# Per-tile gather pass (layers 1 and 2): where the wait for gathered rows sits and which tile it names

A Trainium2 kernel in raw Bass, reviewed for correctness before it was run.

## The reference

~~~python
import numpy as np
import jax
import jax.numpy as jnp
def _softmax(x, axis=-1):
    return jax.nn.softmax(x, axis=axis)
def _gelu(x):
    return jax.nn.gelu(x, approximate=True)
def _silu(x):
    return jax.nn.silu(x)
def _sigmoid(x):
    return jax.nn.sigmoid(x)
def _layernorm(x, axis=-1, eps=1e-05):
    m = jnp.mean(x, axis=axis, keepdims=True)
    v = jnp.var(x, axis=axis, keepdims=True)
    return (x - m) / jnp.sqrt(v + eps)
def _scatter_add(tgt, idx, src, axis=0):
    return tgt.at[idx].add(src)
def _segment_sum(src, seg, n):
    return jax.ops.segment_sum(src, seg, n)
kernel_name = 'mk_gnn_preln_d4_gnn_r8_81ebe8'
def setup_inputs(seed: int=0):
    np.random.seed(seed)
    _w = jnp.asarray
    def _rec_inputs():
        import jax
        import jax.numpy as jnp
        _gk = jax.random.key(seed)
        x = -0.000202 + 1 * jax.random.normal(jax.random.fold_in(_gk, 1), (12500, 64), jnp.float32)
        _s = jax.random.randint(jax.random.fold_in(_gk, 2), (100000,), 0, 12500, jnp.int32)
        _d = jax.random.randint(jax.random.fold_in(_gk, 3), (100000,), 0, 12500, jnp.int32)
        _loop = jnp.arange(12500, dtype=jnp.int32)
        src = jnp.concatenate([_s, _d, _loop])
        dst = jnp.concatenate([_d, _s, _loop])
        _o = jnp.argsort(dst, stable=True)
        src = src[_o]
        dst = dst[_o]
        edge_attr_64 = -5.16925e-05 + 1.00005 * jax.random.normal(jax.random.fold_in(_gk, 13), (212500, 64), jnp.float32)
        edge_weight = jax.random.uniform(jax.random.fold_in(_gk, 15), (212500,), jnp.float32, 0.0, 1)
        return (x, src, dst, edge_attr_64, edge_weight)
    x, src, dst, edge_attr_64, edge_weight = _rec_inputs()
    def _L0_gnn_setup():
        import jax, jax.numpy as jnp
        import numpy as np
        N = 12500
        E = 200000
        IN_F = 64
        OUT_F = 64
        BN_EPS = 1e-05
        def _t_o_inv_perm(n):
            idx = np.arange(n)
            p = idx * 4 % n + idx * 4 // n
            inv = np.empty(n, dtype=np.int64)
            inv[p] = idx
            return (p, inv)
        def make_hamilton(weight):
            r, i, j, k = jnp.split(weight, 4, axis=1)
            hamilton = jnp.concatenate([jnp.concatenate([r, -i, -j, -k], axis=1), jnp.concatenate([i, r, -k, j], axis=1), jnp.concatenate([j, k, r, -i], axis=1), jnp.concatenate([k, -j, i, r], axis=1)], axis=0)
            return hamilton
        key = jax.random.key(seed)
        ks = jax.random.split(key, 5)
        x = jax.random.normal(ks[0], (N, IN_F), dtype=jnp.float32)
        edge_row = jax.random.randint(ks[1], (E,), 0, N, dtype=jnp.int64)
        edge_col = jax.random.randint(ks[2], (E,), 0, N, dtype=jnp.int64)
        edge_val = jax.random.uniform(ks[3], (E,), dtype=jnp.float32)
        stdv = np.sqrt(6.0 / (IN_F // 4 + OUT_F))
        weight = jax.random.uniform(ks[4], (IN_F // 4, OUT_F), minval=-stdv, maxval=stdv, dtype=jnp.float32)
        gamma = jnp.ones((OUT_F,), dtype=jnp.float32)
        beta = jnp.zeros((OUT_F,), dtype=jnp.float32)
        return {'x': x, 'edge_row': edge_row, 'edge_col': edge_col, 'edge_val': edge_val, 'weight': weight, 'gamma': gamma, 'beta': beta}
    _L0_gnn_all = _L0_gnn_setup()
    _L0_gnn_in = {k: v for k, v in _L0_gnn_all.items() if k in ('weight', 'gamma', 'beta')}
    del _L0_gnn_all
    def _L1_gnn_setup():
        import jax, jax.numpy as jnp
        import numpy as np
        N_NODES = 12500
        N_EDGES = 156250
        D_IN = 64
        D_OUT = 64
        key = jax.random.key(seed)
        k1, k2, k3, k4 = jax.random.split(key, 4)
        features = jax.random.normal(k1, (N_NODES, D_IN), dtype=jnp.float32)
        limit = float(np.sqrt(6.0 / (D_IN + D_OUT)))
        weight = jax.random.uniform(k2, (D_IN, D_OUT), minval=-limit, maxval=limit, dtype=jnp.float32)
        bias = jnp.zeros((D_OUT,), dtype=jnp.float32)
        src = jax.random.randint(k3, (N_EDGES,), 0, N_NODES, dtype=jnp.int32)
        dst = jax.random.randint(k4, (N_EDGES,), 0, N_NODES, dtype=jnp.int32)
        return {'features': features, 'weight': weight, 'bias': bias, 'src': src, 'dst': dst, 'n_nodes': N_NODES}
    _L1_gnn_all = _L1_gnn_setup()
    _L1_gnn_in = {k: v for k, v in _L1_gnn_all.items() if k in ('weight', 'bias')}
    del _L1_gnn_all
    def _L2_gnn_setup():
        import jax, jax.numpy as jnp
        import numpy as np
        N_NODES = 12500
        N_EDGES = 200000
        D = 64
        key = jax.random.key(seed)
        ks = jax.random.split(key, 7)
        x = jax.random.normal(ks[0], (N_NODES, D), dtype=jnp.float32)
        edge_index = jax.random.randint(ks[1], (2, N_EDGES), 0, N_NODES, dtype=jnp.int64)
        edge_attr = jax.random.normal(ks[2], (N_EDGES, D), dtype=jnp.float32)
        s = 1.0 / np.sqrt(D)
        W1 = jax.random.normal(ks[3], (D, D), dtype=jnp.float32) * s
        b1 = jnp.zeros((D,), dtype=jnp.float32)
        W2 = jax.random.normal(ks[4], (D, D), dtype=jnp.float32) * s
        b2 = jnp.zeros((D,), dtype=jnp.float32)
        return {'x': x, 'edge_index': edge_index, 'edge_attr': edge_attr, 'W1': W1, 'b1': b1, 'W2': W2, 'b2': b2}
    _L2_gnn_all = _L2_gnn_setup()
    _L2_gnn_in = {k: v for k, v in _L2_gnn_all.items() if k in ('W1', 'b1', 'W2', 'b2')}
    del _L2_gnn_all
    def _L3_gnn_setup():
        import jax, jax.numpy as jnp
        import numpy as np
        EPS = 1e-05
        def _bn(h, g, b):
            m = h.mean(axis=0)
            v = ((h - m) ** 2).mean(axis=0)
            return (h - m) * jax.lax.rsqrt(v + EPS) * g + b
        key = jax.random.key(seed)
        ks = jax.random.split(key, 12)
        N, E, G = (6250, 100000, 16)
        Dn = De = Du = Dout = 64
        x = jax.random.normal(ks[0], (N, Dn), jnp.float32)
        edge_index = jax.random.randint(ks[1], (2, E), 0, N, jnp.int64)
        edge_attr = jax.random.normal(ks[2], (E, De), jnp.float32)
        u = jax.random.normal(ks[3], (G, Du), jnp.float32)
        batch = jnp.sort(jax.random.randint(ks[4], (N,), 0, G, jnp.int64))
        s = lambda k, i, o: jax.random.normal(k, (i, o), jnp.float32) * (1.0 / np.sqrt(i))
        return {'x': x, 'edge_index': edge_index, 'edge_attr': edge_attr, 'u': u, 'batch': batch, 'W1a': s(ks[5], Dn + De, Dout), 'g1a': jnp.ones((Dout,)), 'b1a': jnp.zeros((Dout,)), 'W1b': s(ks[6], Dout, Dout), 'g1b': jnp.ones((Dout,)), 'b1b': jnp.zeros((Dout,)), 'W2a': s(ks[7], Dn + Dout + Du, Dout), 'g2a': jnp.ones((Dout,)), 'b2a': jnp.zeros((Dout,)), 'W2b': s(ks[8], Dout, Dout), 'g2b': jnp.ones((Dout,)), 'b2b': jnp.zeros((Dout,))}
    _L3_gnn_all = _L3_gnn_setup()
    _L3_gnn_in = {k: v for k, v in _L3_gnn_all.items() if k in ('u', 'W1a', 'g1a', 'b1a', 'W1b', 'g1b', 'b1b', 'W2a', 'g2a', 'b2a', 'W2b', 'g2b', 'b2b')}
    del _L3_gnn_all
    return {'x': x, 'src': src, 'dst': dst, 'edge_attr_64': edge_attr_64, 'edge_weight': edge_weight, 'L0_gnn_weight': _L0_gnn_in['weight'], 'L0_gnn_gamma': _L0_gnn_in['gamma'], 'L0_gnn_beta': _L0_gnn_in['beta'], 'L1_gnn_weight': _L1_gnn_in['weight'], 'L1_gnn_bias': _L1_gnn_in['bias'], 'L2_gnn_W1': _L2_gnn_in['W1'], 'L2_gnn_b1': _L2_gnn_in['b1'], 'L2_gnn_W2': _L2_gnn_in['W2'], 'L2_gnn_b2': _L2_gnn_in['b2'], 'L3_gnn_u': _L3_gnn_in['u'], 'L3_gnn_W1a': _L3_gnn_in['W1a'], 'L3_gnn_g1a': _L3_gnn_in['g1a'], 'L3_gnn_b1a': _L3_gnn_in['b1a'], 'L3_gnn_W1b': _L3_gnn_in['W1b'], 'L3_gnn_g1b': _L3_gnn_in['g1b'], 'L3_gnn_b1b': _L3_gnn_in['b1b'], 'L3_gnn_W2a': _L3_gnn_in['W2a'], 'L3_gnn_g2a': _L3_gnn_in['g2a'], 'L3_gnn_b2a': _L3_gnn_in['b2a'], 'L3_gnn_W2b': _L3_gnn_in['W2b'], 'L3_gnn_g2b': _L3_gnn_in['g2b'], 'L3_gnn_b2b': _L3_gnn_in['b2b']}
def reference(x, src, dst, edge_attr_64, edge_weight, L0_gnn_weight, L0_gnn_gamma, L0_gnn_beta, L1_gnn_weight, L1_gnn_bias, L2_gnn_W1, L2_gnn_b1, L2_gnn_W2, L2_gnn_b2, L3_gnn_u, L3_gnn_W1a, L3_gnn_g1a, L3_gnn_b1a, L3_gnn_W1b, L3_gnn_g1b, L3_gnn_b1b, L3_gnn_W2a, L3_gnn_g2a, L3_gnn_b2a, L3_gnn_W2b, L3_gnn_g2b, L3_gnn_b2b):
    import jax
    import jax.numpy as jnp
    def _L0_gnn_ref(x, edge_row, edge_col, edge_val, weight, gamma, beta):
        import jax, jax.numpy as jnp
        import numpy as np
        N = 12500
        E = 200000
        IN_F = 64
        OUT_F = 64
        BN_EPS = 1e-05
        def _t_o_inv_perm(n):
            idx = np.arange(n)
            p = idx * 4 % n + idx * 4 // n
            inv = np.empty(n, dtype=np.int64)
            inv[p] = idx
            return (p, inv)
        def make_hamilton(weight):
            r, i, j, k = jnp.split(weight, 4, axis=1)
            hamilton = jnp.concatenate([jnp.concatenate([r, -i, -j, -k], axis=1), jnp.concatenate([i, r, -k, j], axis=1), jnp.concatenate([j, k, r, -i], axis=1), jnp.concatenate([k, -j, i, r], axis=1)], axis=0)
            return hamilton
        n_in = x.shape[1]
        n_out = weight.shape[1]
        hamilton = make_hamilton(weight)
        _, inv_in = _t_o_inv_perm(n_in)
        _, inv_out = _t_o_inv_perm(n_out)
        hamilton = hamilton[inv_in][:, inv_out]
        support = x @ hamilton
        msg = edge_val[:, None] * support[edge_col]
        out = jax.ops.segment_sum(msg, edge_row, num_segments=x.shape[0])
        mean = jnp.mean(out, axis=0)
        var = jnp.mean((out - mean) ** 2, axis=0)
        y = gamma * (out - mean) * jax.lax.rsqrt(var + BN_EPS) + beta
        return jnp.tanh(y)
    def _L1_gnn_ref(features, weight, bias, src, dst, n_nodes):
        import jax, jax.numpy as jnp
        import numpy as np
        N_NODES = 12500
        N_EDGES = 156250
        D_IN = 64
        D_OUT = 64
        ones_e = jnp.ones(src.shape[0], dtype=features.dtype)
        deg_out = jnp.maximum(jax.ops.segment_sum(ones_e, src, num_segments=n_nodes), 1.0)
        deg_in = jnp.maximum(jax.ops.segment_sum(ones_e, dst, num_segments=n_nodes), 1.0)
        h = features * (deg_out ** (-0.5))[:, None] @ weight
        rst = jax.ops.segment_sum(h[src], dst, num_segments=n_nodes)
        rst = rst * (deg_in ** (-0.5))[:, None] + bias
        return rst
    def _L2_gnn_ref(x, edge_index, edge_attr, W1, b1, W2, b2):
        import jax, jax.numpy as jnp
        import numpy as np
        N_NODES = 12500
        N_EDGES = 200000
        D = 64
        src = edge_index[0]
        dst = edge_index[1]
        msg = jax.nn.relu(x[src] + edge_attr)
        agg = jax.ops.segment_sum(msg, dst, num_segments=x.shape[0])
        h = x + agg
        h = jax.nn.relu(h @ W1 + b1)
        return h @ W2 + b2
    def _L3_gnn_ref(x, edge_index, edge_attr, u, batch, W1a, g1a, b1a, W1b, g1b, b1b, W2a, g2a, b2a, W2b, g2b, b2b):
        import jax, jax.numpy as jnp
        import numpy as np
        EPS = 1e-05
        def _bn(h, g, b):
            m = h.mean(axis=0)
            v = ((h - m) ** 2).mean(axis=0)
            return (h - m) * jax.lax.rsqrt(v + EPS) * g + b
        N = x.shape[0]
        row, col = (edge_index[0], edge_index[1])
        h = jnp.concatenate([x[col], edge_attr], axis=1)
        h = jax.nn.relu(_bn(h @ W1a, g1a, b1a))
        h = _bn(h @ W1b, g1b, b1b)
        seg = jax.ops.segment_sum(h, row, num_segments=N)
        cnt = jax.ops.segment_sum(jnp.ones((h.shape[0],), h.dtype), row, num_segments=N)
        agg = seg / jnp.maximum(cnt, 1.0)[:, None]
        h2 = jnp.concatenate([x, agg, u[batch]], axis=1)
        h2 = jax.nn.relu(_bn(h2 @ W2a, g2a, b2a))
        return _bn(h2 @ W2b, g2b, b2b)
    edge_index = jnp.stack([src, dst])
    batch0 = jnp.zeros((12500,), jnp.int32)
    h = jnp.maximum(_layernorm(x, axis=-1), 0.0)
    x = x + _L0_gnn_ref(h, src, dst, edge_weight, L0_gnn_weight, L0_gnn_gamma, L0_gnn_beta)
    h = jnp.maximum(_layernorm(x, axis=-1), 0.0)
    x = x + _L1_gnn_ref(h, L1_gnn_weight, L1_gnn_bias, src, dst, 12500)
    h = jnp.maximum(_layernorm(x, axis=-1), 0.0)
    x = x + _L2_gnn_ref(h, edge_index, edge_attr_64, L2_gnn_W1, L2_gnn_b1, L2_gnn_W2, L2_gnn_b2)
    h = jnp.maximum(_layernorm(x, axis=-1), 0.0)
    x = x + _L3_gnn_ref(h, edge_index, edge_attr_64, L3_gnn_u, batch0, L3_gnn_W1a, L3_gnn_g1a, L3_gnn_b1a, L3_gnn_W1b, L3_gnn_g1b, L3_gnn_b1b, L3_gnn_W2a, L3_gnn_g2a, L3_gnn_b2a, L3_gnn_W2b, L3_gnn_g2b, L3_gnn_b2b)
    return x
_drawn_inputs = setup_inputs
def setup_inputs(seed=0):
    import zlib
    import numpy as np
    out = dict(_drawn_inputs(seed))
    spreads = {'L0_gnn_gamma': (1.0, 0.6),
     'L0_gnn_beta': (0.0, 0.1),
     'L1_gnn_bias': (0.0, 0.1),
     'L2_gnn_b1': (0.0, 0.8),
     'L2_gnn_b2': (0.0, 0.718),
     'L3_gnn_g1a': (1.0, 0.6),
     'L3_gnn_b1a': (0.0, 0.8),
     'L3_gnn_g1b': (1.0, 0.6),
     'L3_gnn_b1b': (0.0, 0.8),
     'L3_gnn_g2a': (1.0, 0.6),
     'L3_gnn_b2a': (0.0, 0.8),
     'L3_gnn_g2b': (1.0, 0.6),
     'L3_gnn_b2b': (0.0, 0.753)}
    factors = {'L3_gnn_u': 8.0}
    for name, (base, spread) in spreads.items():
        noise = np.random.default_rng([zlib.crc32(name.encode()), seed]).standard_normal(out[name].shape)
        drawn = base * np.exp(spread * noise) if base else spread * noise
        out[name] = jnp.asarray(drawn.astype(out[name].dtype))
    for name, factor in factors.items():
        out[name] = (out[name] * factor).astype(out[name].dtype)
    return out
~~~

## The kernel before

This version passed the check below.

Parts that the change does not touch are left out, as marked.

~~~python
from contextlib import ExitStack
import concourse.bass as bass
from concourse import mybir
F32 = mybir.dt.float32
BF16 = mybir.dt.bfloat16
I32 = mybir.dt.int32
I16 = mybir.dt.int16
ALU = mybir.AluOpType
ACT = mybir.ActivationFunctionType
AX = mybir.AxisListType.X
ENG = mybir.EngineType
P = 128
N = 12500
E = 212500
D = 64
NB = -(-N // P)
NP = NB * P
LAST = N - (NB - 1) * P
NT = -(-E // P)
VALID = E - (NT - 1) * P
CH = 16
RING = 128
CHUNKS = RING // CH
UNIT = RING
TP = -(-NT // UNIT) * UNIT
ROUNDS = TP // UNIT
PAD = NP
LAG = 96
KS = TP + LAG
assert NT + NB - 1 <= KS
KC = -(-KS // P)
TS = 1760
assert TS >= E // P + 1 + NB and TS % 160 == 0
TRASH = TS * P
TSS = TS + -(-(TP * P - E) // P)
KT = -(-TS // P)
LEAST = -(-E // P)
BODY = 160
BODIES = TS // BODY
CB = 8
DEEP = 5
NOWHERE = NP - 1
LOW = 1e30
TAIL = 32
LOADS = 48
SLACK = 32
EARLY = SLACK - 4
PAIRS_EARLY = 56
BANK_COUNT = 8
BANK = 512
SPARE = NB + 2
BUCKETS = NB + 1
RW = D + 1
REC = 2 * D + 3
REC_HID, REC_LANE, REC_DST = RW, RW + D, RW + D + 1
Q = NB // 2
GP = 7
GROUPS = Q // GP
EPS = 1e-5
ACT_BUCKETS = 60
BOTH = 2 * SPARE * RW
EXT = 3644
NODE = NB * RW
WEIGHTS = ("hamilton", "l1", "l2a", "l2b", "l3_h", "l3_b", "l3_x", "l3_agg", "l3_out")
VECTORS = ("gamma", "beta", "l2_b1", "l2_b2", "l3_u", "g2a", "b2a", "g2b", "b2b", "scale", "shift")
ROWS = ("l1_bias", "g1a", "b1a", "g1b", "b1b")
class Memory:
    pass
SERIAL = []
def new_semaphore(nc, name):
    SERIAL.append(name)
    return nc.alloc_semaphore(name=f"{name}_{len(SERIAL)}")
def sems(nc, *names):
    return {n: new_semaphore(nc, n) for n in names}
def ring(nc, name, n):
    return [new_semaphore(nc, f"{name}{i}_") for i in range(n)]
def node_rows(ap, lo, hi):
    return ap[lo * P:hi * P, :].rearrange("(b p) f -> p b f", p=P)
def allocate(nc, ctx):
    def sb(name, shape, dt=F32):
        return ctx.enter_context(nc.sbuf_tensor(name, shape, dt))
    def dram(name, shape, dt=F32):
        return nc.dram_tensor(name, shape, dt).ap()
# ... lines 84 to 159 left out
    m.banks = ctx.enter_context(nc.psum_tensor("banks", [P, 8 * 512], F32))
# ... lines 161 to 168 left out
def constants(nc, m):
    with ExitStack() as ctx:
# ... lines 171 to 173 left out
        def _(pool):
# ... lines 175 to 177 left out
            g.iota(m.block_base[:, :], pattern=[[P, SPARE]], base=0, channel_multiplier=0,
                   allow_small_or_imprecise_dtypes=True)
            g.iota(m.block_part[:, :], pattern=[[P, SPARE]], base=0, channel_multiplier=1,
                   allow_small_or_imprecise_dtypes=True)
            pool.wait_ge(s["blank"], 4)
            g.affine_select(out=m.ident[:, :], in_=m.ident[:, :], compare_op=ALU.not_equal, fill=1.0,
                            base=0, pattern=[[-1, P]], channel_multiplier=1)
            g.affine_select(out=m.upto[:, :], in_=m.ones[:, :], compare_op=ALU.is_gt, fill=0.0,
                            base=0, pattern=[[1, P]], channel_multiplier=-1)
            for shift in (-D, 0, D):
                part = g.affine_select(out=m.fold[:, :], in_=m.fold[:, :], compare_op=ALU.not_equal, fill=1.0,
                                       base=shift, pattern=[[-1, P]], channel_multiplier=1)
                part.then_inc(s["iotas"], 1)
                pool.wait_ge(s["iotas"], (shift + D) // D + 1)
# ... lines 192 to 208 left out
def plan_edges(nc, m, a):
    with ExitStack() as ctx:
# ... lines 211 to 213 left out
        sb = lambda name, shape, dt=F32: ctx.enter_context(nc.sbuf_tensor(name, shape, dt))
# ... lines 215 to 224 left out
        bias = sb("bias", [P, BUCKETS])
        base = sb("base", [P, BUCKETS])
        at = lambda n: m.both[:, n * TP:(n + 1) * TP]
        src_i, dst_i, tmp, tmp2, wide, lane_i, junk = (at(n) for n in range(7))
# ... lines 229 to 242 left out
        def _(sp):
# ... lines 244 to 259 left out
            for r in range(3):
                sp.dma_start(m.plan[32 * r:32 * r + 1, :], m.plan_rows[r, :].rearrange("(a k) -> a k", a=1)).then_inc(s["plan_in"], 16)
            sp.wait_ge(s["filled"], 16)
            sp.wait_ge(s["plan_in"], 48)
# ... lines 264 to 281 left out
        def _(pool):
            g = nc.gpsimd
            g.iota(tile_at[:, :], pattern=[[P * P, KT]], base=0, channel_multiplier=P,
                   allow_small_or_imprecise_dtypes=True).then_inc(s["numbers"], 1)
            g.iota(step_no[:, :], pattern=[[P, KC]], base=0, channel_multiplier=1,
                   allow_small_or_imprecise_dtypes=True).then_inc(s["numbers"], 1)
            g.iota(wide, pattern=[[1, TP]], base=0, channel_multiplier=0,
                   allow_small_or_imprecise_dtypes=True).then_inc(s["numbers"], 1)
            pool.wait_ge(s["lane"], 1)
# ... lines 291 to 296 left out
        def _(dve):
# ... lines 298 to 368 left out
            before = m.psum[2][:, 0:BUCKETS]
            v.tensor_scalar(base[:, :], before, float(P), None, ALU.mult).then_inc(s["upto_known"], 1)
            v.tensor_scalar(m.last_tile[:, :], before[:, 1:BUCKETS], -1.0, None, ALU.add).then_inc(s["upto_known"], 1)
            v.tensor_copy(m.tiles_upto[:, :], before[:, 1:BUCKETS])
            dve.wait_ge(s["upto_known"], 2)
            v.tensor_tensor(m.counters[:, 0:NB], m.psum[0][:, 0:NB], base[:, 0:NB], ALU.add).then_inc(s["upto_known"], 1)
            v.tensor_scalar(m.counters[:, NB:BUCKETS], m.psum[0][:, NB:BUCKETS], float(TRASH), None, ALU.add).then_inc(s["upto_known"], 1)
            for c in range(KT):
                dve.wait_ge(s["ended"], c)
                v.tensor_scalar(m.junk[:, 0, 0:NB], base[:, 1:BUCKETS], tile_at[:, c:c + 1], 0.0, ALU.is_le, ALU.add,
                                accum_out=ended[:, c:c + 1]).then_inc(s["ended"], 1)
            dve.wait_ge(s["ended"], KT)
# ... lines 381 to 435 left out
BANKS = ((0, 4), (4, GP))
# ... lines 437 to 445 left out
def in_pairs(engine, units, body, lead=None):
    pairs = units // 2 if lead is None else (units - 1) // 2
    if lead is not None:
        lead(0, 0)
    with engine.Fori(0, pairs) as i:
        for n in range(2):
            if lead is not None:
# ... lines 453 to 463 left out
def node_product(nc, m, sources, weight, put):
    with ExitStack() as ctx:
# ... lines 466 to 477 left out
        def _(pe):
            def turn(i, n):
# ... lines 480 to 482 left out
                for b, (lo, hi) in enumerate(BANKS):
                    for q in range(lo, hi):
                        last = nc.tensor.transpose(m.psum[n % 2 * 2 + b][:, (q - lo) * P:(q - lo + 1) * P],
                                                   m.together[n % 2][:, q * P:(q + 1) * P], m.ident[:, :])
                    last.then_inc(s["turned"], 1)
            def multiply(i, n):
                g = 2 * i + n
                pe.wait_ge(s["put"], two_before(g))
                for b, (lo, hi) in enumerate(BANKS):
                    pe.wait_ge(s["columns"], after(g, b + 1))
                    for q in range(lo, hi):
                        to = m.psum[4 + n * 2 + b][:, (q - lo) * P:(q - lo + 1) * P]
                        last = nc.tensor.matmul(to, m.turned[n][:, q * P:(q + 1) * P], weight[:, :], start=True, stop=True)
                    last.then_inc(s["product"], 1)
            pe.sem_inc(s["columns"], 4)
            pe.sem_inc(s["put"], 4)
# ... lines 499 to 537 left out
def run_values(nc, engine, ap, most):
    _, values = nc.values_load_multi_w_load_instructions(
        ap, engines=(engine,), min_val=0, max_val=most, skip_runtime_bounds_check_because="the plan bounds them")
    return values
def ahead(k, n):
    return k + 1 + n
def group(nc, engine, plan, row, k, most):
    return run_values(nc, engine, plan[32 * row:32 * row + 1, bass.ds(k, 8)], most)
def scatter_by_source(nc, m, a):
    with ExitStack() as ctx:
# ... lines 548 to 559 left out
        def _(sp):
# ... lines 561 to 567 left out
            def both(i, c):
                sp.wait_ge(s["onehot"], i * RING + (c + CHUNKS - 1) * CH + 1 + EARLY)
                settle(sp)
                rows(i + 1, c)
# ... lines 572 to 582 left out
            for r, to in enumerate((m.sorted_block, m.sorted_bank[0:1, :])):
                sp.dma_start(to[:, 0:KT * P], m.plan_rows[3 + r, 0:KT * P].rearrange("(a k) -> a k", a=1)).then_inc(s["rows_back"], 16)
            with sp.Fori(0, ROUNDS - 1) as i:
                for c in range(CHUNKS):
                    both(i, c)
            for c in range(CHUNKS - 2):
                both(ROUNDS - 1, c)
            for c in range(CHUNKS):
                sp.wait_ge(rows_in[c], 16 * (ROUNDS + (1 if c < CHUNKS - 2 else 0)))
            sp.wait_ge(s["rows_back"], 32)
        @block.vector
        def _(dve):
# ... lines 595 to 599 left out
            v.sem_inc(s["cleared"], half)
            v.sem_inc(s["placed"], LAG + EARLY)
            v.sem_inc(s["counted"], LAG + EARLY + 1)
            v.sem_inc(s["idx"], 2)
            v.sem_inc(s["onehot"], EARLY)
            v.sem_inc(s["z_added"], SLACK)
            def beats(i, first, rank):
                blocks, slots = {}, {}
                def place(j):
                    t = i * RING + j
                    dve.wait_ge(s["counted"], t + LAG + EARLY + 1)
                    if j % CH == 0:
                        dve.wait_ge(s["idx"], i * CHUNKS + j // CH + 1)
# ... lines 613 to 615 left out
                def count(j):
                    t = i * RING + j
                    dve.wait_ge(s["placed"], t + LAG + EARLY + 1)
                    v.scalar_tensor_tensor(m.counters[:, :], m.iota_row[:, 0:BUCKETS], m.bucket[:, bass.ds(t, 1)],
                                           m.counters[:, :], ALU.is_equal, ALU.add).then_inc(s["counted"], 1)
# ... lines 621 to 631 left out
                def match(j):
                    k = i * RING + LAG + j
                    if (LAG + j) % 8 == 0:
                        for to, row, most in ((blocks, 0, SPARE - 1), (slots, 2, RING - 1)):
                            to.update(enumerate(group(nc, ENG.DVE, m.plan, row, k, most), j))
                    if (LAG + j) % CH == 0:
                        c = (LAG + j) // CH
                        dve.wait_ge(rows_in[c % CHUNKS], i * 16 + c // CHUNKS * 16 + 16)
                    dve.wait_ge(s["z"], ahead(k - 4, SLACK))
                    v.tensor_scalar(m.onehot[:, j % 4, :], m.row_ring[:, bass.ds(slots[j] * P, P)],
                                    m.block_part[:, bass.ds(blocks[j], 1)], None, ALU.is_equal).then_inc(s["onehot"], 1)
                def add(j):
                    k = i * RING + LAG + j
                    dve.wait_ge(s["z"], ahead(k, SLACK))
                    dve.wait_ge(s["z_added"], k + SLACK)
                    dve.wait_ge(s["cleared"], i * half + LAG // 2 + (j + 2) // 2)
# ... lines 648 to 660 left out
            beats(-1, RING - LAG, False)
            with dve.Fori(0, ROUNDS) as i:
                beats(i, 0, True)
            v.sem_inc(s["z_added"], 1)
        @block.tensor
        def _(pe):
            pe.sem_inc(s["z"], SLACK)
            def beats(i, first, with_pairs):
                blocks = {}
                for j in range(first, RING):
                    k = i * RING + LAG + j
                    if (LAG + j) % 8 == 0:
                        blocks.update(enumerate(group(nc, ENG.PE, m.plan, 0, k, SPARE - 1), j))
                    if with_pairs and j % 2 == 0:
                        q, n = i * half + j // 2, j // 2
# ... lines 676 to 679 left out
                        nc.tensor.matmul(m.psum[4 + n % 4][:, 0:P], m.pair_ring[c % 2][:, n % 8 * P:(n % 8 + 1) * P],
                                         m.w_pair[:, :], start=True, stop=True).then_inc(s["hid"], 1)
                    pe.wait_ge(s["onehot"], ahead(k, EARLY))
                    pe.wait_ge(s["z_added"], ahead(k - 4, SLACK))
                    nc.tensor.matmul(m.psum[j % 4][:, 0:D], m.onehot[:, j % 4, :], m.support[:, bass.ds(blocks[j] * D, D)],
                                     start=True, stop=True).then_inc(s["z"], 1)
            beats(-1, RING - LAG, False)
            with pe.Fori(0, ROUNDS) as i:
                beats(i, 0, True)
        @block.scalar
        def _(act):
# ... lines 691 to 712 left out
            for b in range(NB):
                if b % 8 == 0:
                    last = run_values(nc, ENG.Activation, m.last_tile[0:1, b:min(b + 8, NB)], TS - 1)
                act.dma_start(sorted_tiles[:, bass.ds(last[b % 8], 1), :], m.blank_record[:, :].unsqueeze(1)).then_inc(s["filled"], 16)
            pairs(0, first=True)
            with act.Fori(1, ROUNDS) as i:
                pairs(i)
        @block.gpsimd
        def _(pool):
            pool.wait_ge(s["filled"], 16 * NB)
            with pool.Fori(0, ROUNDS) as i:
                for j in range(RING):
                    slot = j % (2 * CH)
# ... lines 726 to 734 left out
def sum_by_source(nc, m, sums):
    with ExitStack() as ctx:
# ... lines 737 to 751 left out
        def _(sp):
            sp.dma_start(m.dst, m.dst_kept).then_inc(s["dst_in"], 16)
            with sp.Fori(0, BODIES) as i:
                for c in range(chunks):
                    n = i * chunks + c
                    sp.wait_ge(s["summed"], n * CB + CB)
                    settle(sp)
                    sp.dma_start(m.rings[:, c % DEEP * CB * REC:(c % DEEP + 1) * CB * REC],
                                 records[:, bass.ds(i * (BODY * REC) + c * (CB * REC), CB * REC)]).then_inc(rec_in[c % DEEP], 16)
                    last = bounded_values(nc, ENG.SP, m.sorted_block[:, bass.ds(n * CB + CB - 1, 1)], NB)[0]
                    sp.wait_ge(s["evacuated"], last + 1)
                    sp.sem_inc(s["room"], CB)
            sp.wait_ge(s["dst_in"], 16)
        @block.vector
        def _(dve):
# ... lines 767 to 770 left out
            v.sem_inc(s["evacuated"], BANK_COUNT)
            with dve.Fori(0, BODIES) as i:
                for c in range(chunks):
                    n = i * chunks + c
# ... lines 775 to 783 left out
        def _(pe):
            pe.sem_inc(s["summed"], early)
            with pe.Fori(0, BODIES) as i:
                for c in range(chunks):
                    n = i * chunks + c
                    banks = run_values(nc, ENG.PE, m.sorted_bank[0:1, bass.ds(n * CB, CB)], (BANK_COUNT - 1) * BANK)
                    pe.wait_ge(s["room"], n * CB + CB)
                    pe.wait_ge(s["onehot"], n + 1)
# ... lines 792 to 799 left out
        def _(act):
            a = nc.scalar
            act.sem_inc(s["whole"], BANK_COUNT)
            for b in range(NB):
                if b % 8 == 0:
                    ends = bounded_values(nc, ENG.Activation, m.tiles_upto[0:1, b:min(b + 8, NB)], TS)
                act.wait_ge(s["summed"], ends[b % 8] + early)
                act.wait_ge(s["whole"], b + 1)
# ... lines 808 to 823 left out
def gather_by_tile(nc, m, a, layer):
    with ExitStack() as ctx:
        s = sems(nc, "blank", "onehot", "summed", "added", "sum", "message", "taken", "grammed", "gram_done")
        gathered = ring(nc, "gathered", 32)
        idx_in = ring(nc, "idx_in", CHUNKS)
        attr_in = ring(nc, "attr_in", CHUNKS if layer == 2 else 2)
        block = ctx.enter_context(nc.Block())
        GRAM = 4
        plan, targets, index = m.plan, m.dst, m.src_index
        stride = D if layer == 2 else RW
        slots = {1: m.second_ring, 2: m.third_ring[:, 0, :]}[layer]
        width = {1: RW, 2: 2 * D}[layer]
# ... lines 836 to 838 left out
        def _(sp):
            with sp.Fori(0, ROUNDS) as i:
                for c in range(CHUNKS):
                    t = i * RING + c * CH
                    sp.wait_ge(s["summed"], t + CH + NB - RING + SLACK)
                    settle(sp)
                    sp.dma_start(m.idx[:, c * CH:(c + 1) * CH], index[:, bass.ds(t, CH)]).then_inc(idx_in[c], 16)
                    if layer == 1:
                        sp.wait_ge(s["grammed"], i * CHUNKS + c + 1)
                        settle(sp)
                        sp.dma_start(m.gram_ring[c % 2], a["attr_t"][:, bass.ds(i * (RING * D) + c * (CH * D), CH * D)]
                                     ).then_inc(attr_in[c % 2], 16)
                    else:
                        for part in range(2):
                            sp.dma_start(m.third_ring[:, part, c * CH * D:(c + 1) * CH * D],
                                         a["attr_t"][:, bass.ds(i * (RING * D) + c * (CH * D), CH * D)]).then_inc(attr_in[c], 16)
        @block.vector
        def _(dve):
            v = nc.vector
            if layer == 1:
                v.memset(m.both[:, NB * 2 * D:SPARE * 2 * D], 0.0).then_inc(s["blank"], 1)
                v.memset(m.pair[:, :, 0:RW], 0.0).then_inc(s["blank"], 1)
            else:
                v.memset(m.both[:, NB * 2 * D:SPARE * 2 * D], 0.0).then_inc(s["blank"], 1)
                v.tensor_copy(m.pair[:, :, 0:D], m.h[:, :, 0:D]).then_inc(s["blank"], 1)
            if layer == 1:
                v.memset(slots.rearrange("p (s f) -> p s f", f=RW)[:, :, D:RW], 1.0).then_inc(s["blank"], 1)
            v.sem_inc(s["sum"], 2 * CH)
            v.sem_inc(s["added"], SLACK)
            v.sem_inc(s["onehot"], EARLY)
            def match(base, j, tiles, blocks):
                dve.wait_ge(s["summed"], base + j - 3 + SLACK)
                v.tensor_scalar(m.onehot[:, j % 4, :], m.iota_row[:, :], m.block_base[:, bass.ds(blocks[j], 1)],
                                targets[:, bass.ds(tiles[j], 1)], ALU.add, ALU.is_equal).then_inc(s["onehot"], 1)
            def add_block(base, j, blocks):
                k = base + j
                dve.wait_ge(s["summed"], ahead(k, SLACK))
                dve.wait_ge(s["added"], k + SLACK)
                rows = m.both[:, bass.ds(blocks[j] * (2 * D), width)]
                v.tensor_tensor(rows, rows, m.psum[j % 4][:, 0:width], ALU.add).then_inc(s["added"], 1)
            def beats(base, units, i):
                tiles, blocks = [], []
                for j in range(units + 2):
                    if j < units:
                        if j % 8 == 0:
                            blocks += group(nc, ENG.DVE, plan, 0, base + j, SPARE - 1)
                            tiles += group(nc, ENG.DVE, plan, 1, base + j, TP - 1)
                        match(base, j, tiles, blocks)
                    if j >= 2:
                        add_block(base, j - 2, blocks)
            with dve.Fori(0, ROUNDS) as i:
                beats(i * RING, RING, i)
            with dve.Fori(0, LAG // TAIL) as i:
                beats(i * TAIL + TP, TAIL, None)
        @block.tensor
        def _(pe):
            pe.wait_ge(s["blank"], 3)
            if layer == 1:
                nc.tensor.matmul(m.psum[GRAM][0:D, 0:RW], m.zero[:, 0:D], m.zero[:, 0:RW], start=True, stop=False,
                                 skip_group_check=True)
            pe.sem_inc(s["grammed"], 2)
            pe.sem_inc(s["summed"], SLACK)
            def step(base, j, slot_no):
                k = base + j
                pe.wait_ge(s["onehot"], ahead(k, EARLY))
                pe.wait_ge(s["added"], ahead(k - 4, SLACK))
                if layer == 2:
                    rows = m.third_ring[:, :, bass.ds(slot_no * D, D)]
                    to = m.psum[j % 4][:, 0:width].rearrange("p (a f) -> p a f", a=2)
                else:
                    rows, to = slots[:, bass.ds(slot_no * RW, width)], m.psum[j % 4][:, 0:width]
                nc.tensor.matmul(to, m.onehot[:, j % 4, :], rows, start=True, stop=True).then_inc(s["summed"], 1)
            def beats(i):
                for j in range(RING):
                    c = j // CH
                    if j % 8 == 0:
                        numbers = group(nc, ENG.PE, plan, 2, i * RING + j, RING - 1)
                    if layer == 1:
                        if j % CH == 0:
                            pe.wait_ge(attr_in[c % 2], i * (8 * CHUNKS) + c // 2 * 16 + 16)
                        attr = m.gram_ring[c % 2][:, j % CH * D:(j % CH + 1) * D]
                        done = nc.tensor.matmul(m.psum[GRAM][0:D, 0:D], attr, attr, start=False, stop=False,
                                                skip_group_check=True)
                        if j % CH == CH - 1:
                            done.then_inc(s["grammed"], 1)
                        pe.wait_ge(gathered[j % 32], i * (RING // 32 * 16) + j // 32 * 16 + 16)
                    else:
                        pe.wait_ge(s["message"], ahead(i * RING + j, EARLY))
                    step(i * RING, j, numbers[j % 8])
            with pe.Fori(0, ROUNDS) as i:
                beats(i)
            with pe.Fori(0, LAG // TAIL) as i:
                for j in range(TAIL):
                    if j % 8 == 0:
                        numbers = group(nc, ENG.PE, plan, 2, i * TAIL + TP + j, RING - 1)
                    step(i * TAIL + TP, j, numbers[j % 8])
            if layer == 1:
                nc.tensor.matmul(m.psum[GRAM][0:D, 0:RW], m.zero[:, 0:D], m.zero[:, 0:RW], start=False, stop=True,
                                 skip_group_check=True).then_inc(s["gram_done"], 1)
        @block.scalar
        def _(act):
            a_ = nc.scalar
            act.sem_inc(s["message"], EARLY)
            if layer == 2:
                a_.activation(m.pair[:, :, D:2 * D], m.zero[:, 0:D].unsqueeze(1).to_broadcast([P, NB, D]),
                              ACT.Copy).then_inc(s["blank"], 1)
                with act.Fori(0, ROUNDS) as i:
                    for j in range(RING):
                        act.wait_ge(gathered[j % 32], i * (RING // 32 * 16) + j // 32 * 16 + 16)
                        a_.activation(slot(j), slot(j), ACT.Relu).then_inc(s["message"], 1)
            else:
                act.wait_ge(s["gram_done"], 1)
                a_.activation(m.gram[:, 0:D], m.psum[GRAM][0:D, 0:D], ACT.Copy)
        @block.gpsimd
        def _(pool):
            with pool.Fori(0, ROUNDS) as i:
                for j in range(RING):
                    if j % CH == 0:
                        pool.wait_ge(idx_in[j // CH], i * 16 + 16)
                        if layer == 2:
                            pool.wait_ge(attr_in[j // CH], i * 32 + 32)
                    pool.wait_ge(s["summed"], i * RING + j + NB - RING + SLACK)
                    settle(pool)
                    nc.gpsimd.indirect_dma_start(slot(j), None, m.table,
                                                 bass.IndirectOffsetOnAxis(ap=m.idx[:, j:j + 1], axis=0),
                                                 compute_op=ALU.add if layer == 2 else ALU.bypass).then_inc(gathered[j % 32], 16)
def gather_by_source(nc, m):
    with ExitStack() as ctx:
        s = sems(nc, "blank", "taken", "onehot", "summed", "added", "sum", "message", "gram_done")
        rec_in = ring(nc, "rec_in", 5)
        block = ctx.enter_context(nc.Block())
        GRAM = 4
        SLOTS = 5 * CB
        gathered = ring(nc, "gathered", SLOTS)
        chunks = BODY // CB
        records = m.sorted.rearrange("(p t) f -> p (t f)", p=P)
        rec = m.fourth_recs.rearrange("p (s f) -> p s f", f=REC)
        rec_i = m.fourth_recs.bitcast(I32).rearrange("p (s f) -> p s f", f=REC)
        slots = m.fourth_ring.rearrange("p (s f) -> p s f", f=RW)
        tiles = lambda c: slice(c % 5 * CB, c % 5 * CB + CB)
        arrived = lambda i, c: i * (chunks // 5 * 16) + c // 5 * 16 + 16
        landed = lambda i, j: i * (BODY // SLOTS * 16) + j // SLOTS * 16 + 16
        @block.sync
        def _(sp):
            with sp.Fori(0, BODIES) as i:
                for c in range(chunks):
                    sp.wait_ge(s["sum"], i * BODY + c * CB + CB)
                    settle(sp)
                    sp.dma_start(m.fourth_recs[:, c % 5 * CB * REC:(c % 5 + 1) * CB * REC],
                                 records[:, bass.ds(i * (BODY * REC) + c * (CB * REC), CB * REC)]).then_inc(rec_in[c % 5], 16)
        @block.vector
        def _(dve):
            v = nc.vector
            v.memset(m.sums, 0.0).then_inc(s["blank"], 1)
            v.memset(slots[:, :, D:RW], 1.0).then_inc(s["blank"], 1)
            v.sem_inc(s["sum"], SLOTS)
            v.sem_inc(s["added"], SLOTS)
# ... lines 996 to 1005 left out
            def add_hid(i, j):
                dve.wait_ge(gathered[j % SLOTS], landed(i, j))
                to = slots[:, j % SLOTS, 0:D]
                v.tensor_tensor(to, to, rec[:, j % SLOTS, REC_HID:REC_HID + D], ALU.add).then_inc(s["sum"], 1)
            def add_block(i, j, blocks):
                k = i * BODY + j
                dve.wait_ge(s["summed"], ahead(k, SLOTS))
                dve.wait_ge(s["added"], k + SLOTS)
                rows = m.both[:, bass.ds(blocks[j] * RW, RW)]
                v.tensor_tensor(rows[:, 0:D], rows[:, 0:D], m.psum[j % 4][:, 0:D], ALU.add).then_inc(s["added"], 1)
            with dve.Fori(0, BODIES) as i:
                blocks = []
                for j in range(BODY + 2):
                    if j < BODY:
                        if j % CB == 0:
                            blocks += run_values(nc, ENG.DVE, m.sorted_block[:, bass.ds(i * BODY + j, 8)], NB)
                            prepare(i, j // CB)
                        add_hid(i, j)
# ... lines 1024 to 1026 left out
        def _(pe):
            pe.wait_ge(s["blank"], 2)
            nc.tensor.matmul(m.psum[GRAM][0:D, 0:RW], m.zero[:, 0:D], m.zero[:, 0:RW], start=True, stop=False, skip_group_check=True)
            pe.sem_inc(s["summed"], SLOTS)
            with pe.Fori(0, BODIES) as i:
                for j in range(BODY):
                    k, c = i * BODY + j, j // CB
                    pe.wait_ge(s["message"], k + 1)
                    row = slots[:, j % SLOTS, :]
                    nc.tensor.matmul(m.psum[GRAM][0:D, 0:RW], row[:, 0:D], row, start=False, stop=False, skip_group_check=True)
                    if j % CB == 0:
                        pe.wait_ge(s["onehot"], i * chunks + c + 1)
                    pe.wait_ge(s["added"], ahead(k - 4, SLOTS))
                    nc.tensor.matmul(m.psum[j % 4][:, 0:D], m.onehot8[:, c % 4, j % CB, :], row[:, 0:D],
                                     start=True, stop=True).then_inc(s["summed"], 1)
# ... lines 1042 to 1044 left out
        def _(act):
            with act.Fori(0, BODIES) as i:
                for j in range(BODY):
                    act.wait_ge(s["sum"], ahead(i * BODY + j, SLOTS))
                    row = slots[:, j % SLOTS, 0:D]
                    nc.scalar.activation(row, row, ACT.Relu).then_inc(s["message"], 1)
            act.wait_ge(s["gram_done"], 1)
            nc.scalar.activation(m.gram[:, 0:RW], m.psum[GRAM][0:D, 0:RW], ACT.Copy)
        @block.gpsimd
        def _(pool):
            with pool.Fori(0, BODIES) as i:
                for j in range(BODY):
                    if j % CB == 0:
# ... lines 1058 to 1060 left out
                    nc.gpsimd.indirect_dma_start(slots[:, j % SLOTS, 0:D], None, m.table,
                                                 bass.IndirectOffsetOnAxis(ap=rec_i[:, j % SLOTS, REC_DST:REC], axis=0)
                                                 ).then_inc(gathered[j % SLOTS], 16)
def bounded_values(nc, engine, ap, most):
    _, values = nc.values_load_multi_w_load_instructions(ap, engines=(engine,), min_val=0, max_val=most)
    return values
# ... lines 1067 to 1089 left out
def columns_of(nc, m, terms, to, func=ACT.Copy, bias=None):
    T = len(terms)
    assert T <= 2
    units = GROUPS * T
    with ExitStack() as ctx:
        s = sems(nc, "brought", "turned", "columns", "product", "put")
        block = ctx.enter_context(nc.Block())
        def place(i, n):
            return (2 * i + n, 2 * i + n, 0) if T == 1 else (2 * i + n, i + n // 2, n % 2)
        out_bank = lambda n: 4 + (n * 2 if T == 1 else 0)
        @block.gpsimd
        def _(pool):
# ... lines 1102 to 1109 left out
        def _(pe):
            def turn(i, n):
# ... lines 1112 to 1114 left out
                for b, (lo, hi) in enumerate(BANKS):
                    for q in range(lo, hi):
                        last = nc.tensor.transpose(m.psum[n % 2 * 2 + b][:, (q - lo) * P:(q - lo + 1) * P],
                                                   m.together[n % 2][:, q * P:(q + 1) * P], m.ident[:, :])
                    last.then_inc(s["turned"], 1)
            def multiply(i, n):
                u, g, t = place(i, n)
                if terms[t][1] is None:
                    return
                if t == 0:
                    pe.wait_ge(s["put"], two_before(g) if T == 1 else after(g))
                for b, (lo, hi) in enumerate(BANKS):
                    pe.wait_ge(s["columns"], after(u, b + 1))
# ... lines 1128 to 1133 left out
        def _(act):
            a = nc.scalar
            kw = {} if bias is None else {"bias": bias[:, :]}
            part = lambda g, lo, hi: to[:, bass.ds(g * (GP * P) + lo * P, (hi - lo) * P)]
            def copy(i, n):
# ... lines 1139 to 1141 left out
                for b, (lo, hi) in enumerate(BANKS):
                    act.wait_ge(s["turned"], after(u, b + 1))
                    if terms[t][1] is None:
                        settle(act)
                    a.activation(part(g, lo, hi) if terms[t][1] is None else m.turned[n % 2][:, lo * P:hi * P],
                                 m.psum[n % 2 * 2 + b][:, 0:(hi - lo) * P], ACT.Copy).then_inc(s["columns"], 1)
            def finish(i, n):
# ... lines 1149 to 1157 left out
def product_of_columns(nc, m, frm, weight, to, bias=None):
    with ExitStack() as ctx:
# ... lines 1160 to 1173 left out
        def _(act):
            kw = {} if bias is None else {"bias": bias[:, :]}
            def body(i, n):
                g = 2 * i + n
                for b, (lo, hi) in enumerate(BANKS):
                    act.wait_ge(s["product"], g * 2 + b + 1)
                    settle(act)
                    nc.scalar.activation(to[:, bass.ds(g * (GP * P) + lo * P, (hi - lo) * P)],
                                         m.psum[n * 2 + b][:, 0:(hi - lo) * P],
                                         ACT.Copy if bias is None else ACT.Identity, **kw).then_inc(s["put"], 1)
            in_pairs(act, GROUPS, body)
def add_columns(nc, m, frm):
    with ExitStack() as ctx:
# ... lines 1187 to 1198 left out
        def _(pe):
            def body(i, n):
# ... lines 1201 to 1203 left out
                for b, (lo, hi) in enumerate(BANKS):
                    for q in range(lo, hi):
                        last = nc.tensor.transpose(m.psum[n * 2 + b][:, (q - lo) * P:(q - lo + 1) * P],
                                                   m.together[n][:, q * P:(q + 1) * P], m.ident[:, :])
                    last.then_inc(s["turned"], 1)
            pe.sem_inc(s["put"], 4)
            in_pairs(pe, GROUPS, body)
# ... lines 1211 to 1353 left out
def norm_of_edge_input(nc, m):
    with ExitStack() as ctx:
# ... lines 1356 to 1388 left out
        def _(pool):
            nc.gpsimd.affine_select(out=m.valid[:, :], in_=m.valid[:, :], compare_op=ALU.is_gt, fill=0.0,
                                    base=LAST, pattern=[[0, 1]], channel_multiplier=-1).then_inc(s["ready"], 1)
            pool.wait_ge(s["ready"], 4)
            pool.sem_inc(s["group"], 2)
# ... lines 1394 to 1401 left out
        def _(pe):
# ... lines 1403 to 1405 left out
            def body(i, n):
                g = 2 * i + n
                pe.wait_ge(s["brought"], g + 1)
                for b in range(2 * GP):
                    last = nc.tensor.matmul(m.psum[0][0:RW, 0:P], m.counted[n][:, b * RW:(b + 1) * RW],
                                            m.both[:, bass.ds(g * (2 * GP * 2 * D) + b * 2 * D, 2 * D)],
                                            start=False, stop=False, skip_group_check=True)
                last.then_inc(s["group"], 1)
            in_pairs(pe, GROUPS, body)
            nc.tensor.matmul(m.psum[0][0:RW, 0:P], m.zero[:, 0:RW], m.ones[:, :], start=False, stop=True,
# ... lines 1416 to 1521 left out
_SHAPE = (N, D)
def kernel(**inputs):
# ... lines 1524 to 1529 left out
    def give(name, array):
        array = np.ascontiguousarray(array)
        arrays[f"in_{name}"] = array
        given[name] = nc.dram_tensor(f"in_{name}", array.shape, mybir.dt.from_np(array.dtype), kind="ExternalInput").ap()
# ... lines 1534 to 1559 left out
    out = nc.dram_tensor("out_0", _SHAPE, F32, kind="ExternalOutput").ap()
# ... lines 1561 to 1564 left out
~~~

## The change

The gather pass runs a plan of steps, and step k often reads a tile older than tile k because every block boundary adds a step. This version lets each group of eight steps wait only for the newest tile it really reads. The Vector engine loads that tile number from the plan and waits on `message`, and the Tensor engine follows through `onehot` and no longer waits for a gather itself. In layer 1 the Scalar engine, idle until now, turns gather completions into `message` counts, so both layers share one protocol.

~~~diff
--- before.py
+++ after.py
@@ -880,10 +880,12 @@
                 tiles, blocks = [], []
                 for j in range(units + 2):
                     if j < units:
                         if j % 8 == 0:
+                            last = bounded_values(nc, ENG.DVE, plan[32:33, bass.ds(base + j + 7, 1)], TP - 1)[0]
                             blocks += group(nc, ENG.DVE, plan, 0, base + j, SPARE - 1)
                             tiles += group(nc, ENG.DVE, plan, 1, base + j, TP - 1)
+                            dve.wait_ge(s["message"], last + 1 + EARLY)
                         match(base, j, tiles, blocks)
                     if j >= 2:
                         add_block(base, j - 2, blocks)
             with dve.Fori(0, ROUNDS) as i:
@@ -920,11 +922,8 @@
                         done = nc.tensor.matmul(m.psum[GRAM][0:D, 0:D], attr, attr, start=False, stop=False,
                                                 skip_group_check=True)
                         if j % CH == CH - 1:
                             done.then_inc(s["grammed"], 1)
-                        pe.wait_ge(gathered[j % 32], i * (RING // 32 * 16) + j // 32 * 16 + 16)
-                    else:
-                        pe.wait_ge(s["message"], ahead(i * RING + j, EARLY))
                     step(i * RING, j, numbers[j % 8])
             with pe.Fori(0, ROUNDS) as i:
                 beats(i)
             with pe.Fori(0, LAG // TAIL) as i:
@@ -946,8 +945,12 @@
                     for j in range(RING):
                         act.wait_ge(gathered[j % 32], i * (RING // 32 * 16) + j // 32 * 16 + 16)
                         a_.activation(slot(j), slot(j), ACT.Relu).then_inc(s["message"], 1)
             else:
+                with act.Fori(0, ROUNDS) as i:
+                    for j in range(RING):
+                        act.wait_ge(gathered[j % 32], i * (RING // 32 * 16) + j // 32 * 16 + 16)
+                        act.sem_inc(s["message"], 1)
                 act.wait_ge(s["gram_done"], 1)
                 a_.activation(m.gram[:, 0:D], m.psum[GRAM][0:D, 0:D], ACT.Copy)
         @block.gpsimd
         def _(pool):
~~~

## The check

The check is the build for the chip, then a run in the instruction-level simulator with its race detector on. The run must end, and the outputs must be finite and agree with the reference within bounds. The ways it can end:

A. it passes
B. a data race: two accesses to the same memory (SBUF, PSUM or DRAM) that nothing orders, a PSUM bank conflict among them
C. a semaphore race: a wait that different increments can meet, or an increment or clear that is not ordered with a wait and can change what the wait sees
D. deadlock or hang: instructions wait on each other for ever, whether the build finds the cycle, the simulator stops, or the run times out
E. NaN or inf turns up in an output or on the way
F. wrong values: finite, but they differ from the reference by more than the check allows
G. a read of memory that was never written or still holds another tile's data, or an access out of bounds
H. the build refuses the kernel: no space, an operand or instruction that the hardware rules do not allow, or a check of the builder such as low-precision accumulation
I. the chip stops the program with an error

## The review, before the run

Sizes: NT = 1661, TP = 1664, ROUNDS = 13, NB = 98, RING = 128, SLACK = 32, EARLY = 28. Before the padding block a step's tile is k minus the block boundaries passed so far, so it lies between k − 97 and k.

**Rows read by PE.** The order is gather → `gathered` → ACT → `message` → DVE wait → `match` → `onehot` → PE. The tile number does not fall along the plan, so the entry at `base + j + 7` is the group's newest tile. `last + 1 + EARLY` therefore covers all eight steps. Safe, provided ACT's wait really names its own DMA.

**Counts.** `message` starts at 28 in both layers and gains 13·128 = 1664. The largest wait is 1663 + 1 + 28 = 1692, which is exactly reached. The 96 tail steps need no more. `onehot`, `added` and `summed` are unchanged.

**Deadlock.** A group at k needs at most tile k + 7. Its gather needs steps through k − 24, and its index chunk needs steps through at most k − 8. PE can finish k − 1, since DVE has added through k − 3 and PE needs only k − 5. In layer 1 the index load queues behind attribute loads gated by `grammed`. That needs gram work no later than about position k − 26. No cycle.

**Slot reuse.** Gather t waits for steps through t − 31. That step's group waited for a tile no older than t − 128, the tile being overwritten. The ACT Relu and the PE reads of the old slot are therefore ordered, with nothing to spare.

**`m.idx` and attribute chunks.** SP waits for steps through t − 15, which cover tiles through t − 112. The overwritten chunk ends at t − 113. Safe.

**`gathered`, 32 semaphores.** This place deserves the least trust. Tiles t and t + 32 increment the same semaphore. Pool issues t + 32 after `s["summed"], i * RING + j + NB - RING + SLACK`, which means steps through t + 1 are done.

Before the change, PE waited at step t for tile t: directly on its gather in layer 1, through `message` in layer 2. Gather t had therefore landed and been waited for before t + 32 could start. The removed waits carried that guarantee.

Now step t + 1 proves only that the newest tile of its own group has landed. A block holds about 2176 edges, or 17 tiles, so step 39 is at about block 2, tile 37. Take t = 38:
- Gather 70 needs steps through 39 done.
- The group 32..39 waited for tile 37 only.
- Nothing orders gather 38 before gather 70, and both use `gathered[6]`.
- ACT's wait for tile 38 is `38 // 32 * 16 + 16` = 32. Tile 6 gives 16, and either 38 or 70 can supply the rest.

Late in the plan the lag is 97, so by ordering alone about 128 gathers may be open on 32 semaphores, four on each. Pool's other waits, `idx_in` and `attr_in`, lead back through `summed` and add no order. Sharing the gpsimd queue does not help: the Trainium skill's "DMA: Bandwidth & Descriptors" page says completion order is not given by the queue, and that two in-flight DMAs on one semaphore can meet a wait early.

In likely timing a gather lands long before the one 32 tiles later, so values would probably be right. An order-based detector should still object. It might pass if it treats the Pool queue as FIFO or takes order from observed times.

**Build.** `bounded_values` and a register-valued `wait_ge` already appear on SP and ACT. DVE gains one live register per group. The plan index stays inside the range `group` already reads.

**PSUM.** Banks j % 4 and GRAM keep their previous order. Numerics are unchanged.

Chances: A 24%, B 5%, C 62%, D 3%, E 1%, F 1%, G 1%, H 2%, I 1%.

Forecast: C

## The result

The version failed with a semaphore race.

~~~text
SemaphoreRace: Pool (I-31121) increments semaphore 155:gathered31__187 from 80 to 96 and is not ordered after Activation (I-30454)'s wait for it >= 80, which can be met by Pool (I-30895) (incremented it to 80) and also by this update: on hardware the wait may pass after either.
~~~

## The repair

A later version passed the same check. Against the failing version:

~~~diff
--- before.py
+++ after.py
@@ -954,18 +954,20 @@
                 a_.activation(m.gram[:, 0:D], m.psum[GRAM][0:D, 0:D], ACT.Copy)
         @block.gpsimd
         def _(pool):
             with pool.Fori(0, ROUNDS) as i:
                 for j in range(RING):
                     if j % CH == 0:
                         pool.wait_ge(idx_in[j // CH], i * 16 + 16)
                         if layer == 2:
                             pool.wait_ge(attr_in[j // CH], i * 32 + 32)
+                    if j % 8 == 0:
+                        pool.wait_ge(s["message"], i * RING + j + 8 - 32 + EARLY)
                     pool.wait_ge(s["summed"], i * RING + j + NB - RING + SLACK)
                     settle(pool)
                     nc.gpsimd.indirect_dma_start(slot(j), None, m.table,
                                                  bass.IndirectOffsetOnAxis(ap=m.idx[:, j:j + 1], axis=0),
                                                  compute_op=ALU.add if layer == 2 else ALU.bypass).then_inc(gathered[j % 32], 16)
 def gather_by_source(nc, m):
     with ExitStack() as ctx:
         s = sems(nc, "blank", "taken", "onehot", "summed", "added", "sum", "message", "gram_done")
         rec_in = ring(nc, "rec_in", 5)
~~~

## Why

**The fault.** The ring `gathered` has 32 semaphores, indexed `gathered[j % 32]`, so the gathers of tiles t and t + 32 increment the same one. ACT's wait for tile t, `i * (RING // 32 * 16) + j // 32 * 16 + 16`, counts completions and cannot tell which gather made them. The scheme is sound only if gather t + 32 is ordered after the completion of gather t, for example by being issued after ACT's wait for tile t has passed.

**Placing the message.** Among the passes printed, only this one has ACT wait on `gathered`. On `gathered31` the increments come from tiles 31, 63, 95, 127, 159 and 191, giving 16, 32, 48, 64, 80 and 96. The wait for 80 is tile 159 (i = 1, j = 31: 64 + 0 + 16). The increment from 80 to 96 is tile 191 (i = 1, j = 63).

**What gather 191 waits for.**
- Its own wait is 128 + 63 + 98 − 128 + 32 = 193. `summed` starts at 32, so steps 0 to 160 are done.
- Its chunk starts at tile 176. Pool waits `idx_in` for that chunk. SP issued the load after `sp.wait_ge(s["summed"], t + CH + NB - RING + SLACK)`, which is 176 + 16 + 98 − 128 + 32 = 194, so steps 0 to 161 are done. This is the stronger of the two.

Steps 160 and 161 belong to the group 160..167. In the new code the newest gather that group waits for is the tile of step 167, through `last + 1 + EARLY`. That tile is 167 minus the block boundaries passed. A block holds about 17 × 128 = 2176 edges, which is 17 tiles, plus one extra step for its boundary. About nine boundaries have therefore passed by step 167, and the newest tile is about 158.

Nothing then puts gather 159 before gather 191. A count of 80 can be 64 plus either gather's 16, as the tool says.

**Why there first.** For a gather at offset r in the 16-tile chunk starting at T, the chunk load proves step T − 15. That step's group reaches tile T − 9 − b, with b the boundaries passed. Covering tile T + r − 32 needs b ≤ 23 − r. The tightest case is r = 15, which needs b ≤ 8. Gather 175 depends on the group 144..151, where b is about 8, so it is still covered. Gather 191 is the first that is not. The boundary count is an estimate. It agrees with the instance reported.

**Before the change.** At step k PE waited for tile k, directly on its gather in layer 1 and through `message` in layer 2. Step T − 15 done then meant tile T − 15 had landed, which is newer than any T + r − 32. The two removed PE waits carried this order, and the tile-exact wait in `beats` on the Vector engine does not replace it.

**The repair.** Every eighth gather adds `pool.wait_ge(s["message"], i * RING + j + 8 - 32 + EARLY)`. `message` starts at 28 and rises once per tile, after ACT's wait in layer 1 and after its Relu in layer 2. For gathers t to t + 7, tiles 0 to t − 25 must be through ACT, and their predecessors on the same semaphores are t − 32 to t − 25. For the group with 191 the value is 128 + 56 + 8 − 32 + 28 = 188, which is 160 tiles, 0 to 159.

This is a cure: each semaphore has at most one gather in flight, and the old wait has passed before the next increment can come. It adds no cycle, since the new wait needs only ACT's passing of gathers that Pool has already issued. It is the whole repair, and the later version passed.

**Not settled.** The reported semaphore, `gathered31__187`, is layer 1's by its number; the run ended there, so the message says nothing of layer 2, though both run the same Pool loop.

## On a chip

It could do harm: the Trainium skill's page "DMA: Bandwidth & Descriptors" reports that two DMAs in flight on one semaphore let a wait pass before the earlier one has fully landed, with stale data read on trn2. By the code, ACT would then release tile 159 early, and PE in layer 1, or the Relu in layer 2, could use rows of slot 31 that had not arrived. It would need gather 191 to overtake part of gather 159, which looks rare; no chip run is shown.

## The review in hindsight

The letter and mechanism were right. The deciding step was seeing that tiles t and t + 32 share a semaphore and that "the removed waits carried that guarantee".

One step was wrong: "`idx_in` and `attr_in`, lead back through `summed` and add no order". They lead back to a later step. The review itself had the number, in "SP waits for steps through t − 15".

Its worked example therefore fails. Gather 70 lies in the chunk starting at 64, whose load waits for `summed` ≥ 64 + 16 + 98 − 128 + 32 = 82, steps 0 to 49. Step 49's group, 48..55, waited for a tile near 52, so gather 38 is ordered before gather 70.

The order breaks only once about nine boundaries have passed, first at tiles 159 and 191. Working the SP wait through Pool would have found that instance. The conclusion survived because the lag grows to 97.

## What to carry to other kernels

When a wait is moved or made more exact, list everything the old wait ordered besides the data it named; reuse of a ring's semaphores can be among it. For a ring of n semaphores, show that DMA t + n is issued only once DMA t is known to be complete, for example because the wait for DMA t has passed. Follow every wait on the issuing path back to its strongest step, and test late in the run, where a growing lag is largest. In this kernel, restoring the order at the issuer, with a wait on ACT's progress past the older gathers, let the reader's wait stay relaxed.
